# A change to a kernel

A Trainium2 kernel in raw Bass. Each change is traced through the code before it is run; then its result is given, and at the end why.

## The inputs

From the reference program:

~~~python
kernel_name = 'mk_decoder_preln_d2_seqx_r8_1dfb91'
~~~

The reference program's inputs, by name, type and shape:

~~~text
x: float32 [8, 128, 128]
ctx_1024: float32 [8, 128, 128]
mask_Bx1xSxS2_ik1: int32 [8, 1, 128, 128]
L0_attn_W_in: float32 [128, 128]
L0_attn_W_val: float32 [128, 128]
L0_attn_W_q: float32 [128, 128]
L0_attn_W_mix: float32 [4, 128]
L0_attn_W_rout: float32 [128, 128]
L0_attn_W_up: float32 [128, 128]
L0_attn_W_gate: float32 [128, 128]
L0_attn_W_down: float32 [128, 128]
L0_attn_logit_decay: float32 [4, 32]
L0_attn_initial_state: float32 [4, 32]
L0_xattn_Wq: float32 [128, 128]
L0_xattn_bq: float32 [128]
L0_xattn_Wk: float32 [128, 128]
L0_xattn_bk: float32 [128]
L0_xattn_Wv: float32 [128, 128]
L0_xattn_bv: float32 [128]
L0_xattn_Wo: float32 [128, 128]
L0_xattn_bo: float32 [128]
L0_ffn_router_w: float32 [16, 128]
L0_ffn_bias: float32 [16]
L0_ffn_gate_w: float32 [16, 128, 128]
L0_ffn_up_w: float32 [16, 128, 128]
L0_ffn_down_w: float32 [16, 128, 128]
L0_ffn_sh_gate_w: float32 [128, 256]
L0_ffn_sh_up_w: float32 [128, 256]
L0_ffn_sh_down_w: float32 [256, 128]
L1_attn_lt_w_in: float32 [384, 128]
L1_attn_lt_b_in: float32 [384]
L1_attn_lt_w_out: float32 [128, 128]
L1_attn_lt_b_out: float32 [128]
L1_attn_st_w_in: float32 [384, 128]
L1_attn_st_b_in: float32 [384]
L1_attn_st_w_out: float32 [128, 128]
L1_attn_st_b_out: float32 [128]
L1_attn_protos: float32 [8, 128]
L1_attn_fus_w: float32 [128, 256]
L1_attn_fus_b: float32 [128]
L1_ffn_centroids: float32 [8, 128]
L1_ffn_W1: float32 [8, 128, 512]
L1_ffn_b1: float32 [8, 512]
L1_ffn_W2: float32 [8, 512, 128]
L1_ffn_b2: float32 [8, 128]
~~~

## The kernel

This version passes the check below. Parts that the changes do not touch are left out, as marked.

~~~python
from contextlib import ExitStack
import concourse.bass as bass
from concourse import mybir
F32 = mybir.dt.float32
F16 = mybir.dt.float16
BF16 = mybir.dt.bfloat16
I32 = mybir.dt.int32
ALU = mybir.AluOpType
ACT = mybir.ActivationFunctionType
X = mybir.AxisListType.X
B, S, D = 8, 128, 128
H, HD = 16, 8
G, J = 4, 4
# ... lines 14 to 31 left out
        self.kind, self.i, self.n, self.norm = kind, i, n, norm
def one(ap):
    return ap.rearrange("p a n -> p (a n)")
def program(nc, A, out):
    ctx = ExitStack()
    with ctx:
        def sb(name, shape, dt=F32):
            return ctx.enter_context(nc.sbuf_tensor(name, shape, dt))
        def pb(name, cols):
            return ctx.enter_context(nc.psum_tensor(name, [128, cols], F32))
        def sem(name):
            return ctx.enter_context(nc.semaphore(name))
# ... lines 44 to 54 left out
        ident = sb("ident", [128, 128])
# ... lines 56 to 75 left out
        local_gate = sb("local_gate", [128, B * S])
        states = sb("states", [128, B * S])
# ... lines 78 to 80 left out
        mix_rep = sb("mix_rep", [128, B, D])
        ctxT = sb("ctxT", [128, 2, S])
        ctx_tok = sb("ctx_tok", [128, 2, D])
        mask_in = sb("mask_in", [128, 2, S], I32)
        qkv = sb("qkv", [128, 2, 3 * D])
        rope_c = sb("rope_c", [128, 2, 2 * D])
        rope_s = sb("rope_s", [128, 2, 2 * D])
        q_stack = sb("q_stack", [128, 2, H * SLOT], F16)
# ... lines 89 to 106 stand in the diff
        lone = sb("lone", [128, 2, 2])
        lone_x = sb("lone_x", [128, 2, D])
        seg_m = sb("seg_m", [128, 2, 4])
        seg_c = sb("seg_c", [128, 2, SEGS])
        onehot = sb("onehot", [128, 2, SEGS], F16)
# ... lines 112 to 114 left out
        masked = sb("masked", [128, 2, S])
        mask_any = sb("mask_any", [128, 2, 2])
        mask_b = sb("mask_b", [128, 2, S], BF16)
# ... lines 118 to 142 left out
        w0_lo = sb("w0_lo", [128, DEPTH, 3 * 128], F16)
        silu_h = sb("silu_h", [128, DEPTH, 512])
        gated = sb("gated", [128, DEPTH, 512])
        gated_hi = sb("gated_hi", [128, DEPTH, 512], F16)
        gated_lo = sb("gated_lo", [128, DEPTH, 512], F16)
        w1 = sb("w1", [128, 2, 2 * 512 + FC1])
        w1_hi = sb("w1_hi", [128, 2, 2 * 512], F16)
        w1_lo = sb("w1_lo", [128, 2, 2 * 512], F16)
        hid, hid_hi, hid_lo = (a[:, :, :, :].rearrange("p s h (c t) -> p s (h c) t", c=2) for a in (probs, p_hi, p_lo))
        sc = [pb("sc0", 1024), pb("sc1", 1024)]
        bk4, bk5, bk6, bk7 = (pb(f"bk{n}", 512) for n in (4, 5, 6, 7))
        bk7h = bk7[:, :].bitcast(F16)
        bank_a, bank_b = sc[0][:, 0:512], sc[0][:, 512:1024]
# ... lines 156 to 162 stand in the diff
        ld_w0 = [sem("ld_w0a"), sem("ld_w0b"), sem("ld_w0c")]
        ld_w1 = [sem("ld_w1a"), sem("ld_w1b")]
        stored = sem("stored")
        ready, made = sem("ready"), sem("made")
        ln_stats, ln_step, xn_done, xnT_ps, xnT_sb, x_done, x_end = (
            sem(n) for n in ("ln_stats", "ln_step", "xn_done", "xnT_ps", "xnT_sb", "x_done", "x_end"))
        (a_mix_ps, a_mix, a_mixT, a_sub, a_exp, a_proj, a_sig, a_silu, a_upd, a_scan, a_upg, a_qs, a_rs, a_read,
         a_out) = (
            sem("a_" + n) for n in ("mix_ps", "mix", "mixT", "sub", "exp", "proj", "sig", "silu", "upd", "scan",
                                    "upg", "qs", "rs", "read", "out"))
        qk_ps, v_ps, rope_m, rope_rd, qkv_sb, v_sb = (
# ... lines 174 to 183 stand in the diff
                             "d_short_ps", "d_lx", "d_short", "d_shT_ps", "d_shT", "e_mask", "e_q", "e_any"))
        r_ps, r_low, r_exp, r_gates, gT_ps, gT_sb, b2_ps, chained = (
            sem(n) for n in ("r_ps", "r_low", "r_exp", "r_gates", "gT_ps", "gT_sb", "b2_ps", "chained"))
        x_hi, x_lo = sem("x_hi"), sem("x_lo")
        c_whi, c_wlo, c_gu, c_silu, c_act, c_ghi, c_glo, c_y, c_acc = (
            sem("c_" + n) for n in ("whi", "wlo", "gu", "silu", "act", "ghi", "glo", "y", "acc"))
        f_whi, f_wlo, f_h, f_gelu, f_hi, f_lo_p, f_lo_d, f_y, f_acc = (
            sem("f_" + n) for n in ("whi", "wlo", "h", "gelu", "hi", "lo_p", "lo_d", "y", "acc"))
        XN_B, XN_C, XN_D, XN_F = 8, 16, 24, 40
        XT_B, XT_C, XT_D, XT_F = 2, 6, 8, 12
        LN_B, LN_C, LN_D, LN_F = 2, 6, 8, 16
        X_HI = {LN_C: 0, LN_F: 2}
# ... lines 196 to 202 stand in the diff
            return Pair("cross", i, 2 * i, None)
        def long(j):
            first = isinstance(j, int) and j == 0
            return Pair("long", j, UNITS_D if first else UNITS_D - 2 + 6 * j, 0 if first else 2 * j - 1)
        def segment(j):
            first = isinstance(j, int) and j == 0
            return Pair("segment", j, UNITS_D + 2 if first else UNITS_D + 6 * j, None)
        def given(j):
            last = isinstance(j, int) and j == B // 2 - 1
            return Pair("given", j, UNITS_D + 22 if last else UNITS_D + 8 + 6 * j, 7 if last else 2 * j + 2)
# ... lines 213 to 218 left out
        def parts(p, s):
            if p.kind == "given":
                return xn[:, 2 + s, :], ctx_tok[:, s, :], ctx_tok[:, s, :]
            return qkv[:, s, 0:D], qkv[:, s, D:2 * D], qkv[:, s, 2 * D:]
# ... lines 223 to 246 left out
        B_LT, B_ST, B_STO, B_FUS = 768, 1152, 1536, 1664
        def seq(b):
            return one(x_all[:, bass.ds(b, 1), :]) if not isinstance(b, int) else x_all[:, b, :]
        block = ctx.enter_context(nc.Block())
        @block.sync
        def _(sp):
            sp.dma_start(x_all[:, :, :], A["x"].rearrange("b s d -> s b d")).then_inc(ld_x, 16)
            sp.dma_start(ident[:, :], A["ident"]).then_inc(ld_const, 16)
            sp.dma_start(wa[:, :], A["wa"]).then_inc(ld_wa, 16)
            sp.dma_start(decay_in[:, :], A["decay"]).then_inc(ld_wa, 16)
            sp.dma_start(bias_in[:, :], A["bias"].partition_broadcast(2)).then_inc(ld_const, 16)
            sp.dma_start(small[:, :], A["small"]).then_inc(ld_const, 16)
            sp.dma_start(wb[:, :], A["wb"]).then_inc(ld_wb, 16)
            sp.dma_start(rope[:, :], A["rope"]).then_inc(ld_wb, 16)
            sp.dma_start(wd[:, :], A["wd"]).then_inc(ld_wb, 16)
            sp.dma_start(lt_bo[:, :], A["lt_bo"]).then_inc(ld_wb, 16)
            sp.dma_start(r_w[:, :], A["r_w"]).then_inc(ld_wb, 16)
            sp.dma_start(r_bias[:, :], A["r_bias"].partition_broadcast(128)).then_inc(ld_wb, 16)
            sp.dma_start(b2_sb[:, :], A["b2"]).then_inc(ld_wb, 16)
            for e in range(DEPTH):
                sp.dma_start(w0[:, e, :], A["w0"][e]).then_inc(ld_w0[e], 16)
            def load_ctx_t(i):
                sp.dma_start(ctxT[:, :, :], A["ctx_t"][bass.ds(i, 1)].rearrange("a d b s -> (a d) b s")
                             if not isinstance(i, int) else A["ctx_t"][i]).then_inc(ld_ctx_t, 16)
            load_ctx_t(0)
            with sp.Fori(1, B // 2) as i:
                sp.wait_ge(v_ps, 2 * i)
                load_ctx_t(i)
            with sp.Fori(1, E0ALL // DEPTH) as p:
                for slot in range(DEPTH):
                    sp.wait_ge(c_whi, DEPTH * (p - 1) + slot + 1)
                    sp.wait_ge(c_wlo, DEPTH * (p - 1) + slot + 1)
                    sp.dma_start(w0[:, slot, :], A["w0"][bass.ds(DEPTH * p + slot, 1)].rearrange("a d n -> (a d) n"))\
                      .then_inc(ld_w0[slot], 16)
            def load_pair(i):
                pick = (lambda a: a[i]) if isinstance(i, int) else (
                    lambda a: a[bass.ds(i, 1)].rearrange("a d b s -> (a d) b s"))
                sp.dma_start(ctx_tok[:, :, :], pick(A["ctx"])).then_inc(ld_ctx, 16)
                sp.dma_start(mask_in[:, :, :], pick(A["mask"])).then_inc(ld_mask, 16)
            load_pair(0)
# ... lines 287 to 293 stand in the diff
                    sp.wait_ge(f_wlo, 2 * p - 1 + slot)
                    sp.wait_ge(f_gelu, 16 * p + 8 * slot - 8)
                    sp.dma_start(w1[:, slot, :], A["w1"][bass.ds(2 * p + slot, 1)].rearrange("a d n -> (a d) n"))\
                      .then_inc(ld_w1[slot], 16)
            sp.wait_ge(f_acc, 2 * E1)
            sp.dma_start(out.rearrange("b s d -> s b d"), x_all[:, :, :]).then_inc(stored, 16)
            sp.wait_ge(stored, 16)
        @block.gpsimd
        def _(pool):
            def rsqrt(group, count, at=0):
                v, y, t, w = (a[:, 0:count] for a in (ln_var, guess, newton, halley))
# ... lines 305 to 310 left out
                pool.sem_inc(wait_held_p, 1)
                step(pool.tensor_scalar(v, mv[:, at:at + count, 1], EPS, None, ALU.add))
                pool.sem_inc(wait_held_p, 1)
# ... lines 314 to 316 left out
                pool.sem_inc(wait_held_p, 1)
                step(pool.tensor_scalar(t, w, 0.375, -1.25, ALU.mult, ALU.add))
                step(pool.tensor_tensor(t, t, w, ALU.mult))
                pool.sem_inc(wait_held_p, 1)
                step(pool.tensor_scalar(t, t, 1.875, None, ALU.add))
# ... lines 322 to 324 left out
                pool.sem_inc(wait_held_p, 1)
                step(pool.tensor_scalar(t, w, -0.5, 1.5, ALU.mult, ALU.add))
                step(pool.tensor_tensor(rstd[:, at:at + count], y, t, ALU.mult))
                assert taken[0] == LN_STEPS
            pool.memset(ones_f[:, :], 1.0).then_inc(ready, 1)
            pool.memset(ones_h[:, :], 1.0)
            rsqrt(0, 4)
            rsqrt(1, 4, at=4)
# ... lines 333 to 344 stand in the diff
                pool.wait_ge(c_whi, e + 1)
                pool.tensor_tensor(w0_lo[:, slot, :], w0[:, slot, :], w0_hi[:, slot, :], ALU.subtract)\
                    .then_inc(c_wlo, 1)
            def weights1_low(e, slot):
                pool.wait_ge(f_whi, e + 1)
                pool.tensor_tensor(w1_lo[:, slot, :], w1[:, slot, 0:1024], w1_hi[:, slot, :], ALU.subtract)\
# ... lines 351 to 353 left out
            heads = lambda a: a.rearrange("p (h c) -> p h c", c=HD)
            def stage(r, p, q, late=None, ahead=None, last=False):
# ... lines 356 to 359 left out
                    weights1_low(1, 1)
                if r and r.kind == "cross":
# ... lines 362 to 372 stand in the diff
                    pool.tensor_tensor(rstd_any[:, 2:4], rstd[:, 2:4], mask_any[:, :, 1], ALU.mult).then_inc(e_q, 1)
# ... lines 374 to 382 stand in the diff
                        qq, kk, _ = parts(r, s)
                        qs = q_all[:, s, :].rearrange("p (h c) -> p h c", c=SLOT)
                        ks = k_all[:, s, :].rearrange("p (h c) -> p h c", c=SLOT)
                        pool.wait_ge(u_hi, r.n + s + 1)
                        pool.tensor_tensor(qs[:, :, 16:24], heads(qq), qs[:, :, 0:8], ALU.subtract)
                        pool.tensor_tensor(ks[:, :, 8:16], heads(kk), ks[:, :, 0:8], ALU.subtract).then_inc(u_lo, 1)
            attention_b(pool, stage)
            def gated_low(n, k):
                pool.wait_ge(c_ghi, n + 1)
                pool.tensor_tensor(gated_lo[:, k % DEPTH, :], gated[:, k % DEPTH, :], gated_hi[:, k % DEPTH, :],
                                   ALU.subtract).then_inc(c_glo, 1)
# ... lines 394 to 408 left out
            def hidden_low(n, k):
                for fc in range(2):
                    pool.wait_ge(f_hi, 4 * n + fc + 1)
                    pool.tensor_tensor(hid_lo[:, k % 2, fc, :], hid[:, k % 2, fc, :], hid_hi[:, k % 2, fc, :],
                                       ALU.subtract).then_inc(f_lo_p, 1)
# ... lines 414 to 428 left out
        def _(act):
            def evac_xT(dst, src, count):
                act.wait_ge(xnT_ps, count)
                act.activation(dst, src, ACT.Copy).then_inc(xnT_sb, 1)
            def evac_parts(ffn, h):
                t, bank = slice(h * 512, (h + 1) * 512), (bk4, bk5)[h][:, :]
                evac_xT(xnT_all[:, t], bank, XT_OF[ffn] + h + 1)
                act.activation(xT_hi[:, t], bank, ACT.Copy).then_inc(x_hi, 1)
# ... lines 437 to 453 left out
            def weights_high(e, count, slot):
                act.wait_ge(ld_w0[slot], 16 * count)
                if not (isinstance(e, int) and e < DEPTH):
                    act.wait_ge(c_y, 2 * e - 4 if not isinstance(e, int) else
                                1 + max(n for n in range(2 * E0ALL) if place(n)[0] == e - DEPTH))
                act.activation(w0_hi[:, slot, :], w0[:, slot, :], ACT.Copy).then_inc(c_whi, 1)
            def weights1_high(e, count, slot):
                act.wait_ge(ld_w1[slot], 16 * count)
                if not (isinstance(e, int) and e < 2):
                    act.wait_ge(f_y, 2 * e - 2)
                act.activation(w1_hi[:, slot, :], w1[:, slot, 0:1024], ACT.Copy).then_inc(f_whi, 1)
            for e in range(DEPTH):
                weights_high(e, 1, e)
            def exps(n, s):
# ... lines 468 to 481 stand in the diff
                    elif r.kind != "given":
                        act.wait_ge(qk_ps, 8 + 4 * r.i + (2 if r.kind == "segment" else 0) + s + 1)
                        act.activation(qkv[:, s, :], bk5[:, 0:384], ACT.Copy).then_inc(qkv_sb, 1)
            def stacks(n, s):
                act.wait_ge(u_stack_ps, n + 1)
                act.activation(qkT[:, s, :, :].rearrange("p a b -> p (a b)"), bk7h, ACT.Copy).then_inc(u_qkT, 1)
            def stacks_m(n, s):
# ... lines 489 to 505 stand in the diff
                if late:
                    act.wait_ge(d_long_ps, late.i + 1)
# ... lines 508 to 513 left out
                if late:
                    act.wait_ge(d_shT_ps, late.i + 1)
                    act.activation(shortT[:, :, :].rearrange("p s t -> p (s t)"), bk5[:, 256:512], ACT.Copy)\
# ... lines 517 to 524 stand in the diff
                    evac_parts(ahead, 0)
                if r and r.kind in ("cross", "long"):
                    evac_xT(xnT[:, :], bk4[:, 0:256], (XT_B if r.kind == "cross" else XT_D) + r.i + 1)
                if r:
# ... lines 529 to 536 stand in the diff
            attention_b(act, stage)
            evac_parts(LN_C, 1)
# ... lines 539 to 543 left out
            def gated_high(n, k):
                act.wait_ge(c_act, n + 1)
                act.activation(gated_hi[:, k % DEPTH, :], gated[:, k % DEPTH, :], ACT.Copy).then_inc(c_ghi, 1)
# ... lines 547 to 590 left out
        def _(pe):
# ... lines 592 to 656 left out
            def mask_pass(dst, s, swap):
                wide = dst.rearrange("p (g q) -> p g q", g=G)
# ... lines 659 to 664 left out
            def heads(s, half, rows, stationary, moving, mask, swap):
                if mask:
                    for jj in range(2):
                        mask_pass(sc[half][:, jj * 512:(jj + 1) * 512], s, swap)
                for g in range(G):
                    for jj in range(2):
                        r = slice(32 * (2 * half + jj), 32 * (2 * half + jj) + rows)
                        mm = pe.matmul(sc[half][:, jj * 512 + g * 128:jj * 512 + (g + 1) * 128],
                                       stationary(r, g), moving(r, g), start=not mask, stop=True,
                                       skip_group_check=mask)
                return mm
            def scores(p, q, s):
# ... lines 677 to 679 left out
                for half in range(2):
                    if s == 1:
                        pe.wait_ge(u_max, 2 * n - 1 + half)
                    elif q:
                        pe.wait_ge(u_exp, 2 * q.n + 3 + half)
                    heads(s, half, rows, lambda r, g: qkT[r, s, g, :], lambda r, g: qkT[r, s, 4 + g, :],
                          p.kind == "given", False).then_inc(u_s, 1)
            def stack_maxima(p, s):
# ... lines 688 to 691 left out
                for g in range(G):
# ... lines 693 to 695 left out
            def scores_T(q, s):
                n = q.n + s
                pe.wait_ge(u_qmT, n + 1)
                for half in range(2):
                    if s == 1:
                        pe.wait_ge(u_exp, 2 * n - 1 + half)
# ... lines 702 to 729 stand in the diff
                    pe.wait_ge(ld_ctx_t, 16 * r.i + 16)
                    pe.wait_ge(xnT_sb, XT_B + r.i + 1)
                    for s in range(2):
# ... lines 733 to 736 left out
                        for k, lhs in enumerate((xnT[:, s * S:(s + 1) * S], ctxT[:, s, :])):
                            mm = pe.matmul(out_q[:, :, k, :], lhs,
                                           wb[:, 2 * k * D:2 * (k + 1) * D].rearrange("p (a c) -> p a c", a=2),
                                           start=False, stop=True, skip_group_check=True)
                        mm.then_inc(qk_ps, 1)
                        if s == 1:
                            pe.wait_ge(v_sb, r.n + 1)
                        elif q:
                            pe.wait_ge(u_norm, q.n + 2)
# ... lines 746 to 748 left out
                elif r.kind in ("long", "segment"):
                    at, bias, count = (0, B_LT, 4 * r.i) if r.kind == "long" else (3, B_ST, 4 * r.i + 2)
                    pe.wait_ge(xnT_sb, XT_D + r.i + 1)
                    for s in range(2):
                        if s == 1:
                            pe.wait_ge(qkv_sb, count + s)
# ... lines 755 to 757 left out
                    if r.kind == "segment":
                        if q:
                            pe.wait_ge(u_norm, q.n + 2)
                        for s in range(2):
                            mm = pe.matmul(bk6[:, 384 + 8 * s:392 + 8 * s], xnT[:, s * S:(s + 1) * S], wd[:, 10 * D:],
                                           start=True, stop=True)
                        mm.then_inc(d_seg_ps, 1)
            def segments(r):
                pe.wait_ge(d_onehot, r.i + 1)
                for s in range(2):
                    mm = pe.matmul(bk6[:, 400 + 8 * s:408 + 8 * s], ones_f[:, :], onehot[:, s, :],
                                   start=True, stop=True)
# ... lines 770 to 784 stand in the diff
                        add_bias(bk5[:, 128 * s:128 * s + 128], B_O, 128)
                        mm = pe.matmul(bk5[:, 128 * s:128 * s + 128], aoT[:, 0, s, :], wb[:, 5 * D:], start=False,
# ... lines 787 to 793 stand in the diff
                          start=True, stop=True).then_inc(d_long_ps, 1)
                for s in range(2):
                    dst = bk4[:, 128 * s:128 * s + 128]
                    add_bias(dst, B_STO, 128)
                    mm = pe.matmul(dst, aoT[:, 1, s, :], wd[:, 7 * D:8 * D], start=False, stop=True,
                                   skip_group_check=True)
                mm.then_inc(d_short_ps, 1)
            def late_transposes(late):
                pe.wait_ge(d_short, late.i + 1)
                pe.wait_ge(d_long, late.i + 1)
                for s in range(2):
                    mm = pe.transpose(bk5[:, 256 + 128 * s:384 + 128 * s], short[:, s, :], ident[:, :])
                mm.then_inc(d_shT_ps, 1)
            def late_fusion(late):
                pe.wait_ge(d_shT, late.i + 1)
                for s in range(2):
                    dst = bk4[:, 128 * s:128 * s + 128]
                    add_bias(dst, B_FUS, 128)
                    pe.matmul(dst, longT[:, s, :], wd[:, 8 * D:9 * D], start=False, stop=False,
                              skip_group_check=True)
                    mm = pe.matmul(dst, shortT[:, s, :], wd[:, 9 * D:10 * D], start=False, stop=True,
                                   skip_group_check=True)
                mm.then_inc(o_ps, 1)
            def stage(r, p, q, late=None, ahead=None, last=False):
                if q:
                    scores_T(q, 0)
                if p and p.kind == "segment":
                    segments(p)
                if late:
                    late_projections(late, p)
                if p:
                    stack_T(p, q, 0)
                if q:
                    scores_T(q, 1)
                if late:
                    late_transposes(late)
                if p:
                    if p.kind == "given":
                        pe.wait_ge(e_mask, p.i + 1)
                    stack_T(p, q, 1)
                    scores(p, q, 0)
# ... lines 835 to 840 stand in the diff
                    stack_maxima(p, 0)
                if ahead:
                    transposes(bk4[:, :], XN_OF[ahead], 4, at=4)
# ... lines 844 to 850 left out
                    stack_maxima(p, 1)
                if q:
# ... lines 853 to 859 stand in the diff
            def logits(ffn, h, weights, width):
                pe.wait_ge(xnT_sb, XT_OF[ffn] + h + 1)
                for b in range(HALF * h, HALF * (h + 1)):
                    mm = pe.matmul(bk6[:, width * b:width * (b + 1)], xnT_all[:, b * S:(b + 1) * S], weights,
# ... lines 864 to 866 left out
            def gate_up(e, n, k):
                slot, h = k // 2 % DEPTH, k % 2
                if isinstance(n, int):
# ... lines 870 to 892 left out
            pe.wait_ge(u_norm, UNITS_D)
# ... lines 894 to 943 left out
            pe.wait_ge(u_norm, UNITS_D + 24)
# ... lines 945 to 977 left out
        def _(dve):
            def norm_stats(first, count, group, at=0, early=0):
                dve.sem_inc(wait_held, 1)
                for k in range(early, count):
                    op = dve.bn_stats(stats[:, at + k, :], seq(first + k))
                op.then_inc(ln_stats, 1)
                dve.wait_ge(ln_stats, 2 * group + 1)
                dve.sem_inc(wait_held, 1)
                for k in range(count):
                    op = dve.bn_aggr(mv[:, at + k, :], stats[:, at + k, :])
                op.then_inc(ln_stats, 1)
            def early_stats(first, count):
                dve.sem_inc(wait_held, 1)
                for k in range(count):
                    dve.bn_stats(stats[:, k, :], seq(first + k))
            def norm_apply(first, count, group, at=0, scale=rstd):
                dve.wait_ge(ln_step, LN_STEPS * group + LN_STEPS)
# ... lines 995 to 1000 stand in the diff
            norm_apply(0, 4, 0)
            norm_apply(4, 4, 1, at=4)
            dve.wait_ge(ld_const, 48)
            dve.tensor_copy(ident_h[:, :], ident[:, :])
            dve.tensor_copy(ident_b[:, :], ident[:, :])
            dve.tensor_copy(bias_hi[:, :], bias_in[:, :]).then_inc(made, 1)
            dve.wait_ge(made, 1)
            dve.tensor_tensor(bias_lo[:, :], bias_in[:, :], bias_hi[:, :], ALU.subtract).then_inc(made, 1)
            mix = bk6[:, 0:B * NS].rearrange("p (b n) -> p b n", b=B)
# ... lines 1010 to 1017 left out
            dve.tensor_scalar(bias_lo[:, :], bias_lo[:, :], ident[0:2, 1:2], None, ALU.mult).then_inc(made, 1)
# ... lines 1019 to 1036 left out
            for h in range(2):
# ... lines 1038 to 1051 left out
                dve.tensor_tensor(states[:, t], (bk6, bk7)[h][:, :], wg[:, t], ALU.mult).then_inc(a_read, 1)
            for h in range(2):
                xs = x_all[:, HALF * h:HALF * (h + 1), :].rearrange("p b d -> p (b d)")
                dve.wait_ge(a_out, h + 1)
                dve.tensor_tensor(xs, (bk4, bk5)[h][:, :], xs, ALU.add).then_inc(x_done, 1)
                if h == 0:
                    dve.wait_ge(x_done, 1)
                    norm_stats(0, 2, LN_B)
            dve.wait_ge(x_done, 2)
            heads_of = lambda a: a.rearrange("p (h c) -> p h c", c=HD)
# ... lines 1062 to 1069 left out
            def maxima(p, s):
                n, (q_all, _, top) = p.n + s, stacks_of(p)
                for half in range(2):
                    dve.wait_ge(u_s, 2 * n + half + 1)
                    dve.tensor_reduce(smax[:, s, 8 * half:8 * half + 8],
                                      sc[half][:, :].rearrange("p (h k) -> p h k", k=S), X, ALU.max).then_inc(u_max, 1)
                slots = q_all[:, s, :].rearrange("p (g j c) -> p g j c", g=G, c=SLOT)
                m = smax[:, s, :].rearrange("p (j g) -> p g j", j=J)
                dve.wait_ge(u_max, 2 * n + 2)
                dve.tensor_scalar(slots[:, :, :, top], m, -1.0 / MAX_SCALE, None, ALU.mult).then_inc(u_mhi, 1)
# ... lines 1080 to 1109 stand in the diff
                    dve.wait_ge(qk_ps, n + 1)
                    dve.tensor_tensor(rope_c[:, s, :], bk5[:, 0:256], rope[:, 0:256], ALU.mult)
                    dve.tensor_tensor(rope_s[:, s, :], bk5[:, 256:512], rope[:, 256:512], ALU.mult).then_inc(rope_rd, 1)
                    dve.wait_ge(rope_rd, n + 1)
                    dve.tensor_tensor(qkv[:, s, 0:2 * D], rope_c[:, s, :], rope_s[:, s, :], ALU.add).then_inc(rope_m, 1)
            def inputs_segment(p):
                i = p.i
                logits = bk6[:, 384:400].rearrange("p (s e) -> p s e", s=2)
                each = lambda a: a.unsqueeze(2).to_broadcast([128, 2, SEGS])
                falling = small[:, 0:SEGS].unsqueeze(1).to_broadcast([128, 2, SEGS])
                dve.wait_ge(d_seg_ps, i + 1)
                dve.tensor_reduce(seg_m[:, :, 0], logits, X, ALU.max).then_inc(d_lx, 1)
                dve.wait_ge(d_lx, 9 * i + 1)
                dve.tensor_tensor(seg_c[:, :, :], logits, each(seg_m[:, :, 0]), ALU.is_equal).then_inc(d_lx, 1)
                dve.wait_ge(d_lx, 9 * i + 2)
                dve.tensor_tensor(seg_c[:, :, :], seg_c[:, :, :], falling, ALU.mult).then_inc(d_lx, 1)
                dve.wait_ge(d_lx, 9 * i + 3)
                dve.tensor_reduce(seg_m[:, :, 1], seg_c[:, :, :], X, ALU.max).then_inc(d_lx, 1)
                dve.wait_ge(d_lx, 9 * i + 4)
# ... lines 1129 to 1135 left out
                op.then_inc(d_lx, 1)
                dve.wait_ge(d_lx, 9 * i + 5)
                dve.tensor_reduce(seg_bits[:, :, :].rearrange("p s c -> p (s c)"),
                                  seg_code[:, :, :, :].rearrange("p s c e -> p (s c) e"), X, ALU.add).then_inc(d_bits_m, 1)
# ... lines 1140 to 1147 left out
            def counts(p):
# ... lines 1149 to 1151 left out
                dve.tensor_tensor(seg_cnt[:, :, :], in_each, onehot[:, :, :], ALU.mult).then_inc(d_lx, 1)
                dve.wait_ge(d_lx, 9 * i + 6)
                dve.tensor_reduce(seg_m[:, :, 2], seg_cnt[:, :, :], X, ALU.add).then_inc(d_lx, 1)
            def alone(p):
                i = p.i
                dve.wait_ge(d_lx, 9 * i + 7)
                dve.tensor_scalar(lone[:, :, 0], seg_m[:, :, 2], 1.0, None, ALU.is_equal)
                dve.tensor_scalar(lone[:, :, 1], seg_m[:, :, 2], 1.0, None, ALU.not_equal).then_inc(d_lx, 1)
                dve.wait_ge(d_lx, 9 * i + 8)
                for s in range(2):
                    op = dve.tensor_scalar(lone_x[:, s, :], xn[:, s, :], lone[:, s, 0:1], None, ALU.mult)
                op.then_inc(d_lx, 1)
# ... lines 1164 to 1175 left out
                op.then_inc(e_mask, 1)
            def outputs(q):
                if q.kind == "cross":
# ... lines 1179 to 1187 stand in the diff
                dve.tensor_tensor(xT_lo[:, t], xnT_all[:, t], xT_hi[:, t], ALU.subtract).then_inc(x_lo, 1)
            def both(i):
                return x_all[:, bass.ds(2 * i, 2), :] if not isinstance(i, int) else x_all[:, 2 * i:2 * i + 2, :]
            def of_pair(bank):
                return bank[:, 0:256].rearrange("p (s d) -> p s d", s=2)
            def stage(r, p, q, late=None, ahead=None, last=False):
                if ahead == LN_C:
                    dve.wait_ge(x_done, 4)
                if ahead:
                    norm_stats(0, 4, ahead, at=4)
                if last:
# ... lines 1199 to 1205 stand in the diff
                if r and r.kind == "long" and not (isinstance(r.i, int) and r.i == 0):
                    norm_stats(2 * r.i, 2, LN_D + r.norm)
                if r and r.kind == "given":
                    if q.kind == "given":
                        dve.wait_ge(u_st, 2 * q.n + 4)
                    inputs_given(r)
                if p and p.kind == "segment":
                    counts(p)
                if late:
                    dve.wait_ge(d_short_ps, late.i + 1)
                    for s in range(2):
                        op = dve.scalar_tensor_tensor(short[:, s, :], bk4[:, 128 * s:128 * s + 128], lone[:, s, 1:2],
                                                      lone_x[:, s, :], ALU.mult, ALU.add)
                    op.then_inc(d_short, 1)
                if p and p.kind == "segment":
# ... lines 1221 to 1228 stand in the diff
                    norm_apply(r.n, 2, LN_B + r.i)
                if r and r.kind == "long":
                    if p:
                        dve.wait_ge(d_lx, 9 * r.i)
# ... lines 1233 to 1240 stand in the diff
                if r and r.kind == "given":
# ... lines 1242 to 1255 stand in the diff
                    rotate(r)
                if r and r.kind == "segment":
                    inputs_segment(r)
                if q:
                    outputs(q)
                if r and r.kind == "given":
                    dve.wait_ge(e_q, r.i + 1)
                    norm_apply(2 * r.i, 2, LN_D + r.norm, at=2, scale=rstd_any)
                    dve.wait_ge(ld_ctx, 16 * r.i + 16)
                if r:
                    for s in range(2):
                        if r.kind == "cross":
                            dve.wait_ge(rope_m, r.n + s + 1)
                        elif r.kind == "given":
                            dve.wait_ge(xn_done, XN_D + 2 * r.norm + s + 1)
                        else:
                            dve.wait_ge(qkv_sb, 4 * r.i + (2 if r.kind == "segment" else 0) + s + 1)
                        if not (isinstance(r.n, int) and r.n == 0):
                            dve.wait_ge(u_qm_ps, r.n)
# ... lines 1275 to 1281 stand in the diff
            dve.wait_ge(x_done, 2 + B // 2)
            norm_stats(4, 4, LN_C + 1, early=2)
            norm_apply(4, 4, LN_C + 1)
# ... lines 1285 to 1324 left out
            def route_groups():
                other = grp[:, :, :].unsqueeze(2).to_broadcast([128, B, 4, 4])
                own = grp[:, :, :].unsqueeze(3).to_broadcast([128, B, 4, 4])
# ... lines 1328 to 1336 left out
            def route_ranked():
                wide = lambda a: a[:, :, :].unsqueeze(3).to_broadcast([128, B, 4, 4])
# ... lines 1339 to 1370 left out
            for k in range(2 * DEPTH):
# ... lines 1372 to 1374 left out
                add_experts(c_y, c_acc, comb, *of_step(last + k))
                if k < DEPTH:
# ... lines 1377 to 1383 stand in the diff
            dve.wait_ge(r_ps, 2)
            dve.tensor_scalar(sg[:, :, 0:E1], bk6[:, 0:B * E1].rearrange("p (b e) -> p b e", b=B), -88.0, None, ALU.max)\
               .then_inc(r_low, 1)
            def split_hidden(n, k):
# ... lines 1388 to 1391 left out
                dve.tensor_tensor(hid_lo[:, k % 2, 2:4, :], hid[:, k % 2, 2:4, :], hid_hi[:, k % 2, 2:4, :],
                                  ALU.subtract).then_inc(f_lo_d, 1)
# ... lines 1394 to 1403 left out
            wide = wsum[:, :].unsqueeze(2).to_broadcast([128, B, E1])
            dve.tensor_tensor(gates1[:, :, :], s1, wide, ALU.mult).then_inc(r_gates, 1)
# ... lines 1406 to 1478 left out
~~~

## The check

Each version is built for the chip and then run in the instruction-level simulator with its race detector on. The run must end, and the outputs must be finite and agree with the reference within bounds. A version can fail by a data race, a semaphore race, a deadlock, NaN or inf, wrong values, a read of memory that it has not written, or a refusal by the build. The simulator fills memory that was never written with NaN and refuses most reads of bytes that still belong to an earlier tile.

## Change 1, to the kernel above

~~~diff
--- before.py
+++ after.py
@@ -89,18 +89,16 @@
         k_stack = sb("k_stack", [128, 2, H * SLOT], F16)
         q_seg = sb("q_seg", [128, 2, H * SLOT], F16)
         k_seg = sb("k_seg", [128, 2, H * SLOT], F16)
-        v_split = sb("v_split", [128, 2, H, 2 * HD + 1], F16)
+        v_pad = sb("v_pad", [128, 2, G, 160])
+        ones_pad = sb("ones_pad", [128, 160])
         qkT = sb("qkT", [128, 2, 8, S], F16)
         qmT = sb("qmT", [128, 2, G, S], F16)
         smax = sb("smax", [128, 2, H])
         probs = sb("probs", [128, 2, 2, 1024])
         p_hi = sb("p_hi", [128, 2, 2, 1024], F16)
         p_lo = sb("p_lo", [128, 2, 2, 1024], F16)
-        rsum = sb("rsum", [128, 2, H])
-        av_h = sb("av_h", [128, 2, H, HD])
-        av_l = sb("av_l", [128, 2, H, HD])
-        ao = sb("ao", [128, 2, D])
-        aoT = sb("aoT", [128, 2, 2, S])
+        inv_sum = sb("inv_sum", [128, 2, S])
+        aoT = sb("aoT", [128, 3, 2, S])
         longT = sb("longT", [128, 2, S])
         short = sb("short", [128, 2, D])
         shortT = sb("shortT", [128, 2, S])
@@ -156,7 +154,8 @@
         bank_c, bank_d = sc[1][:, 0:512], sc[1][:, 512:1024]
         GATE = (bank_a, bank_b, bk6[:, :])
         UP = (bank_c, bank_d, bk7[:, :])
-        AV = bk6[:, 0:H * 17].rearrange("p (h c) -> p h c", c=17)
+        AV, SUMS = bk6[:, 0:128], bk6[:, 128:256]
+        own = lambda a: a.rearrange("p (i c) -> p i c", c=40)[:, :, 0:HD]
         ld_x, ld_wa, ld_wb, ld_const, ld_ctx_t, ld_ctx, ld_mask = (
             sem(n) for n in ("ld_x", "ld_wa", "ld_wb", "ld_const", "ld_ctx_t", "ld_ctx", "ld_mask"))
         wait_held, wait_held_p = sem("wait_held"), sem("wait_held_p")
@@ -174,10 +173,9 @@
             sem(n) for n in ("qk_ps", "v_ps", "rope_m", "rope_rd", "qkv_sb", "v_sb"))
         u_hi, u_lo, u_stack_ps, u_qkT, u_s, u_max, u_mhi, u_m, u_qm_ps, u_qmT = (
             sem("u_" + n) for n in ("hi", "lo", "stack_ps", "qkT", "s", "max", "mhi", "m", "qm_ps", "qmT"))
-        u_st, u_exp, u_phi_d, u_phi_a, u_plo_d, u_plo_p, u_vhi, u_vlo, u_av, u_rsum, u_norm, u_ao = (
-            sem("u_" + n) for n in ("st", "exp", "phi_d", "phi_a", "plo_d", "plo_p", "vhi", "vlo", "av", "rsum",
-                                    "norm", "ao"))
-        aoT_ps, aoT_sb, o_ps = (sem(n) for n in ("aoT_ps", "aoT_sb", "o_ps"))
+        u_st, u_exp, u_vpad, u_av, u_rsum, u_norm = (
+            sem("u_" + n) for n in ("st", "exp", "vpad", "av", "rsum", "norm"))
+        o_ps, given_ps = (sem(n) for n in ("o_ps", "given_ps"))
         (d_seg_ps, d_onehot, d_bits_m, d_bits, d_cnt_ps, d_long_ps, d_long, d_short_ps, d_lx, d_short, d_shT_ps,
          d_shT, e_mask, e_q, e_any) = (
             sem(n) for n in ("d_seg_ps", "d_onehot", "d_bits_m", "d_bits", "d_cnt_ps", "d_long_ps", "d_long",
@@ -196,7 +194,7 @@
         XN_OF = {LN_C: XN_C, LN_F: XN_F}
         XT_OF = {LN_C: XT_C, LN_F: XT_F}
         UNITS_D = 8
-        AO_D = 4
+        KIND = {"cross": 0, "long": 0, "segment": 1, "given": 2}
         OUT_B = 4
         OUT_D = 6
         def cross(i):
@@ -287,7 +285,7 @@
             for e in range(2):
                 sp.dma_start(w1[:, e, :], A["w1"][e]).then_inc(ld_w1[e], 16)
             with sp.Fori(1, B // 2) as i:
-                sp.wait_ge(u_vlo, UNITS_D + 4 + 6 * i)
+                sp.wait_ge(u_vpad, UNITS_D + 4 + 6 * i)
                 load_pair(i)
             with sp.Fori(1, E1 // 2) as p:
                 for slot in range(2):
@@ -333,12 +331,14 @@
             pool.memset(q_stack[:, :, :], 0.0)
             pool.memset(q_seg[:, :, :], 0.0)
             pool.memset(k_stack[:, :, :], 0.0).then_inc(ready, 1)
-            pool.memset(v_split[:, :, :, 2 * HD:], 1.0)
+            pool.memset(v_pad[:, :, :, :], 0.0)
+            pool.memset(ones_pad[:, :], 0.0).then_inc(ready, 1)
             pool.memset(ranked[:, :, E0:], SENTINEL)
             pool.memset(ranked1[:, :, E1:], SENTINEL)
             pool.memset(comb[:, 0:E0ALL - E0, :], 1.0)
             pool.memset(k_seg[:, :, :].rearrange("p s (h c) -> p s h c", c=SLOT)[:, :, :, 30:32], MAX_SCALE)
-            pool.wait_ge(ready, 2)
+            pool.wait_ge(ready, 3)
+            pool.memset(own(ones_pad[:, :]), 1.0)
             pool.memset(k_stack[:, :, :].rearrange("p s (h c) -> p s h c", c=SLOT)[:, :, :, 24:26], MAX_SCALE)\
                 .then_inc(ready, 1)
             def weights_low(e, slot):
@@ -362,11 +362,6 @@
                     rsqrt(LN_B + r.i, 2)
                 if r and r.kind == "long":
                     rsqrt(LN_D + r.norm, 2)
-                if q:
-                    for s in range(2):
-                        pool.wait_ge((u_phi_d, u_phi_a)[s], q.n + 2)
-                        pool.tensor_tensor(p_lo[:, s, 1, :], probs[:, s, 1, :], p_hi[:, s, 1, :], ALU.subtract)\
-                            .then_inc(u_plo_p, 1)
                 if r and r.kind == "given":
                     rsqrt(LN_D + r.norm, 2, at=2)
                     pool.wait_ge(e_any, 3 * r.i + 3)
@@ -374,9 +369,17 @@
                 if p:
                     for s in range(2):
                         _, _, v = parts(p, s)
-                        pool.wait_ge(u_vhi, p.n + s + 1)
-                        pool.tensor_tensor(v_split[:, s, :, HD:2 * HD], heads(v), v_split[:, s, :, 0:HD],
-                                           ALU.subtract).then_inc(u_vlo, 1)
+                        if p.kind == "cross":
+                            pool.wait_ge(v_sb, p.n + s + 1)
+                        elif p.kind == "given":
+                            pool.wait_ge(ld_ctx, 16 * p.i + 16)
+                        else:
+                            pool.wait_ge(qkv_sb, 4 * p.i + (2 if p.kind == "segment" else 0) + s + 1)
+                        if not (isinstance(p.n, int) and p.n == 0):
+                            pool.wait_ge(u_av, p.n + s - 1)
+                        pool.sem_inc(wait_held_p, 1)
+                        pool.tensor_copy(v_pad[:, s, :, :].rearrange("p g (i c) -> p g i c", c=40)[:, :, :, 0:HD],
+                                         v.rearrange("p (g i c) -> p g i c", g=G, c=HD)).then_inc(u_vpad, 1)
                 if r:
                     q_all, k_all, _ = stacks_of(r)
                     for s in range(2):
@@ -468,14 +471,10 @@
                 for half in range(2):
                     act.wait_ge(u_st, 2 * n + half + 1)
                     act.activation(probs[:, s, half, :], sc[half][:, :], ACT.Exp, scale=HD ** -0.5).then_inc(u_exp, 1)
-            def probs_high(n):
-                for half in range(2):
-                    act.wait_ge(u_exp, 2 * n + half + 1)
-                    act.activation(p_hi[:, 1, half, :], probs[:, 1, half, :], ACT.Copy).then_inc(u_phi_a, 1)
             def inputs(r):
                 for s in range(2):
                     if r.kind != "given" and not (isinstance(r.n, int) and r.n == 0):
-                        act.wait_ge(u_vlo, r.n - 1 + s)
+                        act.wait_ge(u_vpad, r.n - 1 + s)
                     if r.kind == "cross":
                         act.wait_ge(v_ps, r.n + s + 1)
                         act.activation(qkv[:, s, 2 * D:], bk6[:, 384:512], ACT.Copy).then_inc(v_sb, 1)
@@ -489,17 +488,6 @@
                 act.wait_ge(u_qm_ps, n + 1)
                 act.activation(qmT[:, s, :, :].rearrange("p a b -> p (a b)"), bk7h[:, 0:512], ACT.Copy)\
                    .then_inc(u_qmT, 1)
-            def evac_ao(count, kind):
-                act.wait_ge(aoT_ps, count + 1)
-                act.activation(aoT[:, kind, :, :].rearrange("p s t -> p (s t)"), bk4[:, 256:512], ACT.Copy)\
-                   .then_inc(aoT_sb, 1)
-            def outputs(q):
-                if q.kind == "cross":
-                    evac_ao(q.i, 0)
-                elif q.kind == "long":
-                    evac_ao(AO_D + 2 * q.i, 0)
-                elif q.kind == "segment":
-                    evac_ao(AO_D + 2 * q.i + 1, 1)
             def stage(r, p, q, late=None, ahead=None, last=False):
                 if q:
                     exps(q.n, 0)
@@ -517,8 +505,6 @@
                        .then_inc(d_shT, 1)
                 if p:
                     stacks(p.n + 1, 1)
-                if q:
-                    probs_high(q.n + 1)
                 if p:
                     stacks_m(p.n, 0)
                 if ahead:
@@ -529,8 +515,6 @@
                     inputs(r)
                 if p:
                     stacks_m(p.n + 1, 1)
-                if q:
-                    outputs(q)
                 if ahead == LN_F:
                     weights1_high(0, 1, 0)
                     weights1_high(1, 1, 1)
@@ -702,28 +686,26 @@
                     heads(s, half, SLOT, lambda r, g: qkT[r, s, 4 + g, :], lambda r, g: qmT[r, s, g, :],
                           q.kind == "given", True).then_inc(u_st, 1)
             def values(n, s):
-                pe.wait_ge(u_vlo, n + 1)
+                pe.wait_ge(u_vpad, n + 1)
                 if s == 1:
                     pe.wait_ge(u_norm, n)
-                for half in range(2):
-                    if half == 0:
-                        pe.wait_ge(u_plo_d, n + 1)
-                    else:
-                        pe.wait_ge(u_plo_p, n + 1)
-                    for jj in range(2):
-                        for g in range(G):
-                            c = slice((jj * G + g) * 128, (jj * G + g + 1) * 128)
-                            h = 4 * g + 2 * half + jj
-                            pe.matmul(AV[:, h, :], p_hi[:, s, half, c], v_split[:, s, h, :], start=True, stop=False)
-                            mm = pe.matmul(AV[:, h, :], p_lo[:, s, half, c], v_split[:, s, h, :],
-                                           start=False, stop=True)
+                for i in range(J):
+                    if i % 2 == 0:
+                        pe.wait_ge(u_exp, 2 * n + i // 2 + 1)
+                    for g in range(G):
+                        c = slice((i % 2 * G + g) * 128, (i % 2 * G + g + 1) * 128)
+                        pe.matmul(AV[32 * g:32 * g + 32, :], v_pad[:, s, g, 32 * i:32 * i + 32],
+                                  probs[:, s, i // 2, c], start=i == 0, stop=i == J - 1)
+                for i in range(J):
+                    for g in range(G):
+                        c = slice((i % 2 * G + g) * 128, (i % 2 * G + g + 1) * 128)
+                        mm = pe.matmul(SUMS[32 * g:32 * g + 32, :], ones_pad[:, 32 * i:32 * i + 32],
+                                       probs[:, s, i // 2, c], start=i == 0, stop=i == J - 1)
                 mm.then_inc(u_av, 1)
             def normed(r):
                 if r.kind == "cross":
                     transposes(bk4[:, 0:256], XN_B + r.n, 2)
                 if r.kind == "long":
-                    if not isinstance(r.i, int):
-                        pe.wait_ge(aoT_sb, AO_D + 2 * r.i - 1)
                     transposes(bk4[:, 0:256], XN_D + 2 * r.norm, 2)
             def inputs(r, q):
                 if r.kind == "cross":
@@ -770,15 +752,14 @@
                 mm.then_inc(d_cnt_ps, 1)
             def outputs(r, q, late):
                 if q.kind == "given":
-                    return
-                if late:
-                    pe.wait_ge(x_done, OUT_D + late.i + 1)
-                for s in range(2):
-                    pe.wait_ge(u_ao, q.n + s + 1)
-                    mm = pe.transpose(bk4[:, 256 + 128 * s:384 + 128 * s], ao[:, s, :], ident[:, :])
-                mm.then_inc(aoT_ps, 1)
+                    if late:
+                        pe.wait_ge(x_done, OUT_D + late.i + 1)
+                    pe.wait_ge(u_norm, q.n + 2)
+                    for s in range(2):
+                        mm = pe.transpose(bk4[:, 256 + 128 * s:384 + 128 * s], aoT[:, 2, s, :], ident[:, :])
+                    mm.then_inc(given_ps, 1)
                 if q.kind == "cross":
-                    pe.wait_ge(aoT_sb, q.i + 1)
+                    pe.wait_ge(u_norm, q.n + 2)
                     if r:
                         pe.wait_ge(rope_rd, r.n + 2)
                     for s in range(2):
@@ -787,7 +768,8 @@
                                        stop=True, skip_group_check=True)
                     mm.then_inc(o_ps, 1)
             def late_projections(late, p):
-                pe.wait_ge(aoT_sb, AO_D + 2 * late.i + 2)
+                pe.wait_ge(u_norm, late.n + 2)
+                pe.wait_ge(x_end, late.i + 1)
                 if p:
                     pe.wait_ge(qkv_sb, 4 * p.i + 4)
                 pe.matmul(bk5[:, 0:256], wd[:, 6 * D:7 * D], aoT[:, 0, :, :].rearrange("p s t -> p (s t)"),
@@ -835,6 +817,8 @@
                 if late:
                     late_fusion(late)
                 if q:
+                    if p and p.kind == "segment":
+                        pe.wait_ge(d_lx, 9 * p.i + 6)
                     values(q.n, 0)
                 if p:
                     scores(p, q, 1)
@@ -853,7 +837,7 @@
                     if ahead:
                         pe.wait_ge(x_hi, X_HI[ahead] + 1)
                     outputs(r, q, late)
-            pe.wait_ge(ready, 3)
+            pe.wait_ge(ready, 4)
             pe.wait_ge(made, 4)
             pe.wait_ge(ld_wb, 7 * 16)
             attention_b(pe, stage)
@@ -995,6 +979,7 @@
                 for k in range(count):
                     dve.tensor_scalar(xn[:, at + k, :], seq(first + k), mv[:, at + k, 0:1],
                                       scale[:, at + k:at + k + 1], ALU.subtract, ALU.mult).then_inc(xn_done, 1)
+            dve.sem_inc(x_end, 1)
             dve.wait_ge(ld_x, 16)
             norm_stats(0, 4, 0)
             norm_stats(4, 4, 1, at=4)
@@ -1080,30 +1065,11 @@
                 dve.wait_ge(u_mhi, n + 1)
                 dve.scalar_tensor_tensor(slots[:, :, :, top + 1], m, -1.0 / MAX_SCALE, slots[:, :, :, top],
                                          ALU.mult, ALU.subtract).then_inc(u_m, 1)
-            def probs_parts(n, s):
-                if s == 0:
-                    for half in range(2):
-                        dve.wait_ge(u_exp, 2 * n + half + 1)
-                        dve.tensor_copy(p_hi[:, s, half, :], probs[:, s, half, :]).then_inc(u_phi_d, 1)
-                    dve.wait_ge(u_phi_d, n + 1)
-                else:
-                    dve.wait_ge(u_phi_a, n)
-                dve.tensor_tensor(p_lo[:, s, 0, :], probs[:, s, 0, :], p_hi[:, s, 0, :], ALU.subtract)\
-                   .then_inc(u_plo_d, 1)
-            def normalise(n, s):
-                r = rsum[:, s, :]
+            def normalise(n, s, kind):
                 dve.wait_ge(u_av, n + 1)
-                dve.reciprocal(r, AV[:, :, 2 * HD]).then_inc(u_rsum, 1)
+                dve.reciprocal(inv_sum[:, s, :], SUMS).then_inc(u_rsum, 1)
                 dve.wait_ge(u_rsum, n + 1)
-                wide = r.unsqueeze(2).to_broadcast([128, H, HD])
-                dve.tensor_tensor(av_h[:, s, :, :], AV[:, :, 0:HD], wide, ALU.mult)
-                dve.tensor_tensor(av_l[:, s, :, :], AV[:, :, HD:2 * HD], wide, ALU.mult).then_inc(u_norm, 1)
-                dve.wait_ge(u_norm, n + 1)
-                dve.tensor_tensor(heads_of(ao[:, s, :]), av_h[:, s, :, :], av_l[:, s, :, :], ALU.add).then_inc(u_ao, 1)
-            def values_high(p, s):
-                if p.kind == "cross":
-                    dve.wait_ge(v_sb, p.n + s + 1)
-                dve.tensor_copy(v_split[:, s, :, 0:HD], heads_of(parts(p, s)[2])).then_inc(u_vhi, 1)
+                dve.tensor_tensor(aoT[:, KIND[kind], s, :], AV, inv_sum[:, s, :], ALU.mult).then_inc(u_norm, 1)
             def rotate(p):
                 for s in range(2):
                     n = p.n + s
@@ -1179,9 +1145,9 @@
                     dve.wait_ge(o_ps, q.i + 1)
                     dve.tensor_tensor(both(q.i), of_pair(bk5), both(q.i), ALU.add).then_inc(x_done, 1)
                 elif q.kind == "given":
-                    for s in range(2):
-                        dve.wait_ge(u_ao, q.n + s + 1)
-                        dve.tensor_tensor(seq(2 * q.i + s), ao[:, s, :], seq(2 * q.i + s), ALU.add).then_inc(x_end, 1)
+                    dve.wait_ge(given_ps, q.i + 1)
+                    dve.tensor_tensor(both(q.i), bk4[:, 256:512].rearrange("p (s d) -> p s d", s=2), both(q.i),
+                                      ALU.add).then_inc(x_end, 1)
             def low_part(ffn, h):
                 t = slice(h * 512, (h + 1) * 512)
                 dve.wait_ge(x_hi, X_HI[ffn] + h + 1)
@@ -1199,7 +1165,7 @@
                     if q.kind == "cross":
                         dve.wait_ge(x_done, 5)
                     else:
-                        dve.wait_ge(x_end, 6)
+                        dve.wait_ge(x_end, 4)
                     early_stats(4, 2)
                 if r and r.kind == "cross" and not (isinstance(r.i, int) and r.i == 0):
                     norm_stats(r.n, 2, LN_B + r.i)
@@ -1221,8 +1187,6 @@
                     if late:
                         dve.wait_ge(d_short, late.i + 1)
                     alone(p)
-                if q:
-                    probs_parts(q.n, 0)
                 if ahead:
                     norm_apply(0, 4, ahead, at=4)
                 if r and r.kind == "cross":
@@ -1233,8 +1197,6 @@
                     norm_apply(2 * r.i, 2, LN_D + r.norm)
                 if p:
                     maxima(p, 0)
-                if q:
-                    probs_parts(q.n + 1, 1)
                 if late:
                     dve.wait_ge(o_ps, OUT_B + late.i + 1)
                     dve.tensor_tensor(both(late.i), of_pair(bk4), both(late.i), ALU.add).then_inc(x_done, 1)
@@ -1242,14 +1204,11 @@
                     dve.wait_ge(x_done, OUT_D + r.i + 1)
                     norm_stats(2 * r.i, 2, LN_D + r.norm, at=2)
                 if q:
-                    normalise(q.n, 0)
+                    normalise(q.n, 0, q.kind)
                 if p:
-                    values_high(p, 0)
                     maxima(p, 1)
                 if q:
-                    normalise(q.n + 1, 1)
-                if p:
-                    values_high(p, 1)
+                    normalise(q.n + 1, 1, q.kind)
                 if ahead:
                     low_part(ahead, 0)
                 if r and r.kind == "cross":
@@ -1275,7 +1234,7 @@
                         split_high(r, s)
                     if r.kind == "segment":
                         segment_rows(r)
-            dve.wait_ge(ready, 3)
+            dve.wait_ge(ready, 4)
             dve.wait_ge(made, 4)
             dve.wait_ge(ld_wb, 7 * 16)
             attention_b(dve, stage)
@@ -1377,7 +1336,7 @@
                     gate(last + k + 3, k + 3)
             dve.wait_ge(c_acc, 2 * E0ALL)
             attention_de(dve, stage)
-            dve.wait_ge(x_end, B)
+            dve.wait_ge(x_end, B // 2 + 1)
             norm_stats(4, 4, LN_F + 1, early=2)
             norm_apply(4, 4, LN_F + 1)
             low_part(LN_F, 1)
~~~

### Trace

1. Hunks in order.
- Buffers: `v_split`, `rsum`, `av_h`, `av_l`, `ao` go; `v_pad` [128,2,4,160], `ones_pad`, `inv_sum` come; `aoT` gets three kinds.
- `AV`, `SUMS` become bk6 columns 0:128 and 128:256; `own` is added.
- Semaphores: the `u_phi`, `u_plo`, `u_vhi`, `u_vlo`, `u_ao`, `aoT_*` families go; `u_vpad`, `given_ps` come; `KIND` replaces `AO_D`.
- SP: `load_pair` waits on `u_vpad`.
- Pool: memsets, `ready` up to 4; the `p_lo` work goes; the V copy into `v_pad` waits on `u_av`.
- ACT: `probs_high`, `evac_ao`, `outputs` go; `inputs` waits on `u_vpad`.
- PE: `values` is transposed into bk6; `normed` loses a wait; `outputs` transposes given pairs into bk4 256:512; `late_projections` waits on `u_norm` and `x_end`; a `d_lx` wait precedes `values`; `ready` 4.
- DVE: one starting increment of `x_end`; `normalise` writes `aoT`; the given output is one add per pair; `x_end` thresholds 4 and B//2+1.

2. Space and layout. Removed: 1088 + 128 + 3·1024 = 4288 bytes. Added: 2560 + 640 + 1024 + 1024 = 5248. Growth is 960 bytes per partition, small. Window i of `v_pad` is columns 32i to 32i+31, and the value block is at 40i, so at offset 8i: i=0 gives 0, i=1 gives 8, i=3 gives 120-96=24. Output row is 32g+8i+c, which is feature 8(4g+i)+c; the old head `4 * g + 2 * half + jj` agrees, with i = 2·half+jj. `ones_pad` gives each row its head's sum. Values are right.

3. Does interleaving four groups in bk6 clear partial sums? Each g writes its own quadrant 32g. The Trainium skill's page on PSUM says a first matmul clears bits over the bank times the written quadrants. The AV chain of quadrant g ends at i=3 before the SUMS chain starts there, and only bits are cleared, not data. It closes.

4. Initialisation. `ready` counts: ones_f 1, k_stack 2, ones_pad 3, the 24:26 columns 4. `pool.wait_ge(ready, 3)` precedes the 1.0 memset of `ones_pad`, and PE waits for 4, incremented by the memset behind it. The zeros of `v_pad` precede `ready` 3. Both operands of the new matmuls are F32, and DVE takes at most one PSUM input per instruction (`AV` with `inv_sum`). Legal.

5. `v_pad` reuse. Unit p.n+s overwrites the slot of unit p.n+s-2, whose read is complete at `u_av` = p.n+s-1, the value waited for. Does Pool waiting there block PE? Pool's norm steps and `e_q` for r come before this wait, and `u_vpad` for q was given a stage earlier. ACT's `inputs` wait for r.n-1+s gets the same dependency on `u_av` that it had through `values_high` behind `normalise`. No cycle in the ordinary stages. `load_pair(i)` waits for UNITS_D+4+6i, which is given(i-1).n+2: 18 for i=1, 30 for i=3. Correct.

6. AV reuse across stages lost the `u_plo_d` wait. May `values(q.n, 0)` overwrite bk6 before the previous `normalise`? After a cross or given q, `outputs` waits `u_norm` q.n+2. With q=segment(j), the previous q is long(j), and PE has no direct wait. The low stack that `stack_T(p, q, 0)` transposes follows `u_hi` from DVE's `split_high`, placed after `normalise(q.n + 1, 1, q.kind)` in DVE's queue. The waits inside `stack_T` are left out, so that order is not fully visible. With late=segment(3), `u_norm` late.n+2 covers it directly.

7. `aoT` reuse. Kind 0 in cross: DVE waits `o_ps` q.i+1 before the next write. Kinds 0 and 1 in the second block: DVE waits `d_short_ps` late.i+1 before `normalise` of the later long. Kind 2: DVE waits `given_ps`. Closed.

8. Pair order from the numbering: long0=8, segment0=10, long1=12, segment1=14, given0=16, long2=18, segment2=20, given1=22, long3=24, segment3=26, given2=28, given3=30. In a stage with r=given(j), DVE waits `x_done` ≥ OUT_D+j+1, which the late block of segment(j) increments. For j=0: r=given0, p=segment1, q=long1, late=segment0. For j=2: q=long3, late=segment2.

9. `x_end` values: 1 from the start, then given0 makes 2, given1 makes 3, given2 makes 4, given3 makes 5. The final `x_end` wait of B//2+1 = 5 agrees, and the last-stage wait of 4 means given0 to given2.

10. Does `pe.wait_ge(x_end, late.i + 1)` resolve on each trip? Late=segment0 needs 1, present from the start. Late=segment1 needs 2: given0 (unit 16) is q in the stage before q=long2, so it resolves. Late=segment2 needs 3: given1 (22) precedes q=long3 (24). It resolves.

11. Last trip: late=segment3 needs 4, hence the output of given2. Where is given2? In the stage with r=given3, DVE evaluates `q.kind` without a guard, so q exists. The only given q that can stand beside an r of kind given is given2; for given0 and given1, r is a segment. That stage runs `dve.wait_ge(x_done, OUT_D + r.i + 1)` = 10 before `normalise(q.n, 0, q.kind)`. `x_done` 10 comes from late=segment3, which therefore is processed no later than this stage. Even if q were segment3 there, given2 would come later still. The stage call itself is left out, but any placement satisfying those printed lines has this order.

12. The cycle. On PE, `late_projections(late, p)` stands before `values(q.n, 0)`, so PE stops for `x_end` ≥ 4 before given2's values. `x_end` is 3. The fourth increment is DVE's add after `given_ps` ≥ 3, which PE issues in `outputs`, after `values` of given2. DVE meanwhile waits for `d_short_ps` 4 from the same blocked PE function. Neither can move.

13. Remaining places. bk6 counts at columns 400 onward are read by DVE in `counts`; the wait `d_lx` ≥ 9·p.i+6 keeps PE's values off that bank. ACT's V read of bk6 precedes the next `exps` in its queue, and `values` waits `u_exp`. The given transposes use bk4 256:512; the late block's writes to bk4 are what the `x_end` wait protects, and in the tail stage the given output comes after late, not before. No certain earlier fault was found.

14. Weighing. The left-out waits of `stack_T` leave a small possibility of a race on AV. The wait of 4 for late=segment3 is certain on every schedule: PE waits for an increment that depends on its own later instructions. The forecast is a hang near the end of the second attention block.

Verdict before the run: it deadlocks (chance of passing: 4 in 100).

### Result

The version deadlocked.

~~~text
DeadlockException: Deadlock detected!
simulate(): machine quiescent with 33 timeline(s) still parked — deadlock:
  core 0 I-1750: parked on SemWait { wait: SyncWait { sync_type: semaphore, id: 168, ant_name: Some("d_long_ps"), wait_mode: sem_ge_imm, wait_value: Some(4), wait_reg: None }, receive_overhead_ns: 8 }
  core 0 I-4737: parked on SemWait { wait: SyncWait { sync_type: semaphore, id: 123, ant_name: Some("x_end"), wait_mode: sem_ge_imm, wait_value: Some(4), wait_reg: None }, receive_overhead_ns: 29 }
[cut]
~~~

## Trying a fix

Steps 11 and 12 found this fault. The parked wait on "x_end" for 4 is PE's `pe.wait_ge(x_end, late.i + 1)` with late.i = 3; "d_long_ps" for 4 is the increment behind it. The message is cut. Here q is given2, so only q.i + 1 = 3 can be required.

~~~diff
--- before.py
+++ after.py
@@ -768,7 +768,7 @@
                                        stop=True, skip_group_check=True)
                     mm.then_inc(o_ps, 1)
-            def late_projections(late, p):
+            def late_projections(late, p, q):
                 pe.wait_ge(u_norm, late.n + 2)
-                pe.wait_ge(x_end, late.i + 1)
+                pe.wait_ge(x_end, (q.i if q and q.kind == "given" else late.i) + 1)
                 if p:
                     pe.wait_ge(qkv_sb, 4 * p.i + 4)
@@ -803,5 +803,5 @@
                     segments(p)
                 if late:
-                    late_projections(late, p)
+                    late_projections(late, p, q)
                 if p:
                     stack_T(p, q, 0)
~~~

With q given2 the wait becomes 3, reached when given1's add finished, so bk4 is still guarded against every earlier given output. Given2's own transposes come later and wait for `x_done` 10. Other late stages keep their counts. The risk is a fault in the tail that the hang hid, such as a bank reuse around given3 or wrong values; the earlier stages already ran without a reported race. Chance of passing: 85 in 100.

The patched version passed the check.

The run confirms that a wait of `q.i + 1` beside a given q ends the hang and that nothing behind it fails this check; the patched version was not run on a chip. The patch cures the fault. It gives up no part of the change and no overlap, since the value 3 was already required when late was segment2. No other printed wait needs the same mend.

## Why change 1 failed

A wait must not need an increment that depends on later instructions of the same queue; this rule rests on the code. Before the change the given output was added from `ao` in SBUF, so no bk4 read had to be awaited there, and the late block's `aoT_sb` count came from segment transposes that PE had already issued. A chip would hang too (not run); the Trainium skill's page on debugging hangs names unsatisfiable semaphore waits as a cause.

The trace in hindsight. The forecast was right, by steps 11 and 12. Step 2 is false: "2560 + 640 + 1024 + 1024 = 5248". `v_pad` is 2·4·160 F32 elements, 5120 bytes, so the sum is 7808 and the growth over 4288 is 3520, not 960. Step 12 is false in "DVE meanwhile waits for `d_short_ps` 4": with r = given3 and q = given2, DVE first meets `dve.wait_ge(u_st, 2 * q.n + 4)`, value 60. PE supplies that only in `scores_T(q, 1)`, after `late_projections`. The cycle stands either way. The placement in step 11 was inferred, as the stage calls are left out; the patched version bears it out, since it changes the count only where q is of kind given, and it passed. Step 6's doubt about AV rested on the left-out `stack_T` waits; the patched version keeps those lines and passed with the race detector on.

To carry over. When a wait is added at the head of a pipelined stage on a count raised by another pair's output, work out its value for the tail stage too, where the pair order changes, and check that the needed increment does not come from later in the same stage.
